# A change to a kernel

A Trainium2 kernel in Tile for eight cores. Each change is traced through the code before it is run; then its result is given, and at the end why.

## The inputs

From the reference program:

~~~python
kernel_name = 'mk_adj_preln_d2_adj_r2_8fb99b'
~~~

The reference program's inputs, by name, type and shape, before any split over the cores:

~~~text
x: bfloat16 [2048, 256]
adj: bfloat16 [2048, 2048]
L0_gnn_W_sa: bfloat16 [256, 256]
L0_gnn_a_sa: bfloat16 [1, 512]
L0_gnn_W_gcnb: bfloat16 [256, 256]
L0_gnn_b_gcnb: bfloat16 [256]
L0_gnn_Wa: bfloat16 [1, 512]
L0_gnn_ba: bfloat16 [1]
L0_gnn_Wb: bfloat16 [1, 512]
L0_gnn_bb: bfloat16 [1]
L1_gnn_weight: bfloat16 [256, 256]
L1_gnn_bias: bfloat16 [256]
L1_gnn_node_w: bfloat16 [256, 1]
L1_gnn_edge_w: bfloat16 [256, 256]
~~~

## The kernel

This version passes the check below.

~~~python
from concourse import mybir
from concourse.masks import make_identity
A = mybir.AluOpType
F = mybir.ActivationFunctionType
E = mybir.EngineType
f32 = mybir.dt.float32
bf = mybir.dt.bfloat16
X = mybir.AxisListType.X
NEG = -9000000000000000.0
def input_shard_spec():
    eight = ("core_a", "core_b", "hbm")
    return {"x": (eight, None), "adj": (eight, None)}
def kernel(tc, ins, outs):
    with tc.manual_schedule(engines={E.PE, E.DVE, E.Activation, E.Pool, E.SP}):
        emit(tc, ins, outs)
def emit(tc, ins, outs):
    nc = tc.nc
    out = outs[0]
    V, S, G, T = nc.vector, nc.scalar, nc.gpsimd, nc.tensor
    sp, ac = nc.sync, nc.scalar
    with tc.sbuf_pool(name="sb", bufs=1) as sb, tc.sbuf_pool(name="wk", bufs=2) as wk, tc.psum_pool(
        name="ps", bufs=1
    ) as ps:
        def bank(b, shape, dt, name):
            return ps.tile(list(shape), dt, name=name, offset=2048 * b)
        def late(dma, after):
            tc.add_manual_dep(
                dma.ins,
                after.ins.name,
                mybir.DependencyInfo(mybir.DependencyClass.Sync, mybir.DependencyReason.DATA),
                reason="keep the DMA engines free for the exchange",
            )
        sra = sb.tile([128, 8, 2], f32, name="sra")
        h0a = [sb.tile([128, 8, 256], bf, name=f"h0a{t}") for t in range(2)]
        hwa = sb.tile([128, 8, 516], bf, name="hwa")
        kTa = [sb.tile([128, 8, 256], bf, name=f"kTa{t}") for t in range(2)]
        supa = [sb.tile([128, 8, 129], f32, name=f"supa{t}") for t in range(2)]
        oa = [sb.tile([128, 8, 256], bf, name=f"oa{t}") for t in range(2)]
        xb = sb.tile([128, 2, 256], bf, name="xb")
        sp.dma_start(out=xb[:], in_=ins["x"][:, :].rearrange("(t p) d -> p t d", p=128))
        Wsa = sb.tile([128, 2, 256], bf, name="Wsa")
        sp.dma_start(out=Wsa[:], in_=ins["L0_gnn_W_sa"][:, :].rearrange("(k p) h -> p k h", p=128))
        rowA = sb.tile([4, 128], bf, name="rowA")
        sp.dma_start(out=rowA[:], in_=ins["L0_gnn_a_sa"][:, :].rearrange("o (r c) -> (o r) c", c=128))
        adj = sb.tile([128, 2, 2048], bf, name="adj")
        adjv = ins["adj"][:, :].rearrange("(t p) j -> p t j", p=128)
        for h in range(2):
            sp.dma_start(out=adj[:, :, h * 1024 : h * 1024 + 1024], in_=adjv[:, :, h * 1024 : h * 1024 + 1024])
        rowB = sb.tile([10, 128], bf, name="rowB")
        sp.dma_start(out=rowB[0:4, :], in_=ins["L0_gnn_Wa"][:, :].rearrange("o (r c) -> (o r) c", c=128))
        sp.dma_start(out=rowB[4:8, :], in_=ins["L0_gnn_Wb"][:, :].rearrange("o (r c) -> (o r) c", c=128))
        sp.dma_start(out=rowB[8:10, :], in_=ins["L1_gnn_node_w"][:, :].rearrange("(r c) o -> (r o) c", c=128))
        brow = sb.tile([1, 258], bf, name="brow")
        sp.dma_start(out=brow[:, 0:256], in_=ins["L0_gnn_b_gcnb"][:].unsqueeze(0))
        sp.dma_start(out=brow[:, 256:257], in_=ins["L0_gnn_ba"][:].unsqueeze(0))
        sp.dma_start(out=brow[:, 257:258], in_=ins["L0_gnn_bb"][:].unsqueeze(0))
        half = sb.tile([128, 2], f32, name="half")
        V.memset(half[:], -0.5)
        ones = sb.tile([128, 128], bf, name="ones")
        V.memset(ones[:], 1.0)
        onesf = sb.tile([128, 128], f32, name="onesf")
        V.memset(onesf[:], 1.0)
        tbl = sb.tile([128, 2], f32, name="tbl")
        S.activation(tbl[:], half[:], F.Exp)
        idn = sb.tile([128, 128], bf, name="idn")
        make_identity(nc, idn[:])
        cc_ctx = tc.collective(
            replica_groups=[list(range(8))],
            shared_outs=[t[:] for t in (sra, *h0a, hwa, *kTa, *supa, *oa)],
            sems=10,
        )
        with cc_ctx as cc:
            def bcast(i, dst, src):
                inc = cc.remote_dma_broadcast_einops(dst, src, remote_sem=cc.sems[i], repeat="R p f -> S p R f")
                cc.wait_inc(cc.sems[i], inc, acquire=[dst])
                return cc.last_trigger
            def spin(dst, n):
                for _ in range(n):
                    T.matmul(dst, lhsT=ones[:], rhs=ones[:, 0:1].to_broadcast([128, 512]), start=True, stop=True)
            warm = bank(0, [128, 512], f32, "warm")
            spin(warm[:], 6)
            st = sb.tile([128, 2, 6], f32, name="st")
            mv = sb.tile([128, 2, 2], f32, name="mv")
            ve = sb.tile([128, 2], f32, name="ve")
            r0 = sb.tile([128, 2], f32, name="r0")
            for t in range(2):
                V.bn_stats(st[:, t], xb[:, t])
            for t in range(2):
                V.bn_aggr(mv[:, t], st[:, t])
            V.tensor_scalar(ve[:], mv[:, :, 1], 1e-5, None, A.add)
            G.tensor_tensor(r0[:], ve[:], half[:], A.pow)
            hc = sb.tile([128, 2, 256], f32, name="hc")
            h0 = sb.tile([128, 2, 256], bf, name="h0")
            for t in range(2):
                V.tensor_scalar(hc[:, t], xb[:, t], mv[:, t, 0:1], 0.0, A.subtract, A.max)
            ctp = bank(2, [128, 4], bf, "ctp")
            T.transpose(ctp[:], rowA[:], idn[0:4, 0:4])
            colA = sb.tile([128, 4], bf, name="colA")
            S.copy(colA[:], ctp[:])
            wtp = bank(1, [128, 2, 256], bf, "wtp")
            for hk in range(2):
                for dk in range(2):
                    T.transpose(wtp[:, hk, dk * 128 : dk * 128 + 128], Wsa[:, dk, hk * 128 : hk * 128 + 128], idn[:])
            WsT = sb.tile([128, 2, 256], bf, name="WsT")
            S.copy(WsT[:], wtp[:])
            spin(warm[:], 1)
            wrp = bank(3, [128, 256], f32, "wrp")
            for hk in range(2):
                T.matmul(
                    wrp[:],
                    lhsT=colA[:, 2 + hk : 3 + hk].to_broadcast([128, 128]),
                    rhs=WsT[:, hk],
                    start=hk == 0,
                    stop=hk == 1,
                )
            wlp = bank(6, [128, 2], f32, "wlp")
            for dk in range(2):
                for hk in range(2):
                    T.matmul(
                        wlp[:, dk : dk + 1],
                        lhsT=WsT[:, hk, dk * 128 : dk * 128 + 128],
                        rhs=colA[:, hk : hk + 1],
                        start=hk == 0,
                        stop=hk == 1,
                    )
            adjT = sb.tile([128, 16, 256], bf, name="adjT")
            adp = []
            def adj_tr(q):
                adp.append(bank((4, 1, 6, 7)[q], [128, 4, 256], bf, f"adp{q}"))
                for jj in range(4):
                    J = 2 * (4 * (q // 2) + jj) + q % 2
                    for t in range(2):
                        T.transpose(adp[q][:, jj, t * 128 : t * 128 + 128], adj[:, t, J * 128 : J * 128 + 128], idn[:])
            S.activation(h0[:, 0], hc[:, 0], F.Copy, scale=r0[:, 0:1])
            V.tensor_scalar(h0[:, 1], hc[:, 1], r0[:, 1:2], None, A.mult)
            raw = sb.tile([128, 2], f32, name="raw")
            srm = sb.tile([128, 2], f32, name="srm")
            for t in range(2):
                junk = wk.tile([128, 256], f32, name="junk")
                V.tensor_tensor_reduce(junk[:], hc[:, t], wrp[:], 1.0, 0.0, A.mult, A.add, raw[:, t : t + 1])
            whi = sb.tile([128, 2], bf, name="whi")
            V.tensor_copy(whi[:], wlp[:])
            V.tensor_tensor(srm[:], raw[:], r0[:], A.mult)
            wlo = sb.tile([128, 2], bf, name="wlo")
            V.tensor_tensor(wlo[:], wlp[:], whi[:], A.subtract)
            bcast(0, sra[:], srm[:])
            for t in range(2):
                bcast(1 + t, h0a[t][:], h0[:, t])
            htp = bank(2, [128, 2, 256], bf, "htp")
            for t in (1, 0):
                for k in range(2):
                    T.transpose(htp[:, k, t * 128 : t * 128 + 128], h0[:, t, k * 128 : k * 128 + 128], idn[:])
            hT = sb.tile([128, 2, 256], bf, name="hT")
            S.copy(hT[:], htp[:])
            adj_tr(0)
            slp = bank(5, [128, 256], f32, "slp")
            n = 0
            for k in range(2):
                for w in (whi, wlo):
                    T.matmul(slp[:], lhsT=w[:, k : k + 1].to_broadcast([128, 128]), rhs=hT[:, k], start=n == 0, stop=n == 3)
                    n += 1
            bjo = sb.tile([128, 2], f32, name="bjo")
            S.activation(bjo[:], srm[:], F.Exp, scale=-0.01)
            slb = sb.tile([128, 256], f32, name="slb")
            S.copy(slb[:], slp[:])
            V.tensor_copy(adjT[:, 0:4], adp[0][:])
            adj_tr(1)
            hwp = bank(3, [128, 2, 256], f32, "hwp")
            for t in range(2):
                for k in range(2):
                    T.matmul(hwp[:, t], lhsT=hT[:, k, t * 128 : t * 128 + 128], rhs=Wsa[:, k], start=k == 0, stop=k == 1)
            slc = bank(0, [128, 2], f32, "slc")
            for t in range(2):
                n = 0
                for k in range(2):
                    for w in (whi, wlo):
                        T.matmul(
                            slc[:, t : t + 1],
                            lhsT=hT[:, k, t * 128 : t * 128 + 128],
                            rhs=w[:, k : k + 1],
                            start=n == 0,
                            stop=n == 3,
                        )
                        n += 1
            adj_tr(2)
            hw = sb.tile([128, 2, 258], bf, name="hw")
            for c in range(2):
                G.tensor_copy(hw[:, :, 256 + c], bjo[:])
            S.copy(adjT[:, 4:8], adp[1][:])
            for t in range(2):
                mark = S.activation(hw[:, t, 0:256], hwp[:, t], F.Copy, scale=bjo[:, t : t + 1])
            epb = sb.tile([128, 2], f32, name="epb")
            S.activation(epb[:], slc[:], F.Exp, scale=0.01)
            hwv = hwa[:].rearrange("p r (t f) -> p r t f", t=2)
            Wgx = sb.tile([128, 2, 258], bf, name="Wgx")
            late(sp.dma_start(out=Wgx[:, :, 0:256], in_=ins["L0_gnn_W_gcnb"][:, :].rearrange("(k p) h -> p k h", p=128)), mark)
            Ew = sb.tile([128, 2, 256], bf, name="Ew")
            sp.dma_start(out=Ew[:], in_=ins["L1_gnn_edge_w"][:, :].rearrange("(k p) h -> p k h", p=128))
            Wt = sb.tile([128, 2, 256], bf, name="Wt")
            sp.dma_start(out=Wt[:], in_=ins["L1_gnn_weight"][:, :].rearrange("(k p) h -> p k h", p=128))
            biasb = sb.tile([128, 256], bf, name="biasb")
            sp.dma_start(out=biasb[:], in_=ins["L1_gnn_bias"][:].partition_broadcast(128))
            ET = sb.tile([128, 16, 256], bf, name="ET")
            BIG = 1.0e9
            nms, zts = [], []
            def nm_g(g):
                nm = wk.tile([128, 4, 256], bf, name="nm")
                V.tensor_scalar(nm[:], adjT[:, g * 4 : g * 4 + 4], 0.0, BIG, A.is_equal, A.mult)
                nms.append(nm)
                zts.append(wk.tile([128, 4, 256], f32, name="zt", bufs=3))
            def sr_col(g, jj):
                return sra[:, 4 * (g // 2) + jj, g % 2 : g % 2 + 1]
            def z_g(g, lo, hi):
                for jj in range(lo, hi):
                    V.scalar_tensor_tensor(zts[g][:, jj], slb[:], sr_col(g, jj), nms[g][:, jj], A.add, A.max)
            zps = {}
            def z_pool_a(g, jj):
                zps[g] = wk.tile([128, 256], f32, name="zp")
                G.tensor_scalar(zps[g][:], slb[:], sr_col(g, jj), 0.0, A.add, A.max)
            def z_pool_b(g, jj):
                G.tensor_tensor(zts[g][:, jj], zps[g][:], nms[g][:, jj], A.add)
            def exp_g(g):
                S.activation(ET[:, g * 4 : g * 4 + 4], zts[g][:], F.Exp, scale=-0.99)
            agg = bank(0, [128, 512], f32, "agg")
            def t_mm(g):
                t = g % 2
                for rr in range(4):
                    r = 4 * (g // 2) + rr
                    for k in range(2):
                        T.matmul(
                            agg[:, k * 256 : k * 256 + 256],
                            lhsT=h0a[t][:, r, k * 128 : k * 128 + 128],
                            rhs=adjT[:, g * 4 + rr],
                            start=g == 0 and rr == 0 and k == 0,
                            stop=g == 3 and rr == 3 and k == 1,
                        )
            ctb = bank(2, [128, 10], bf, "ctb")
            nm_g(0)
            z_pool_a(1, 3)
            bcast(3, hwa[:], hw[:].rearrange("p t f -> p (t f)"))
            z_g(0, 0, 4)
            t_mm(0)
            adj_tr(3)
            nm_g(1)
            z_pool_b(1, 3)
            z_pool_a(2, 3)
            exp_g(0)
            z_g(1, 0, 3)
            t_mm(1)
            S.copy(adjT[:, 8:12], adp[2][:])
            V.tensor_copy(adjT[:, 12:16], adp[3][:])
            nm_g(2)
            z_pool_b(2, 3)
            z_pool_a(3, 3)
            exp_g(1)
            z_g(2, 0, 3)
            t_mm(2)
            nm_g(3)
            z_pool_b(3, 3)
            exp_g(2)
            z_g(3, 0, 3)
            t_mm(3)
            V.tensor_scalar(epb[:], epb[:], 1e-5, None, A.mult)
            T.transpose(ctb[:], rowB[:], idn[0:10, 0:10])
            TT = sb.tile([128, 2, 256], bf, name="TT")
            S.copy(TT[:], agg[:].rearrange("p (k i) -> p k i", k=2))
            exp_g(3)
            colB = sb.tile([128, 10], bf, name="colB")
            V.tensor_copy(colB[:], ctb[:])
            for k in range(2):
                V.tensor_copy(Wgx[:, k, 256:258], colB[:, k : 5 + k : 4])
            nmask = sb.tile([128, 2, 2048], bf, name="nmask")
            V.tensor_scalar(nmask[:, 0], adj[:, 0], 0.0, NEG, A.is_le, A.mult)
            xh = sb.tile([128, 2, 256], f32, name="xh")
            V.tensor_scalar(xh[:], xb[:], 0.5, None, A.add)
            xa = [bank((1, 4)[t], [128, 257], f32, f"xa{t}") for t in range(2)]
            def u_mm(ti, lo, hi):
                for Q in range(lo, hi):
                    q = Q // 4
                    r, tj = 4 * (q // 2) + Q % 4, q % 2
                    T.matmul(
                        xa[ti][:],
                        lhsT=ET[:, Q, ti * 128 : ti * 128 + 128],
                        rhs=hwv[:, r, tj, 0:257],
                        start=Q == 0,
                        stop=Q == 15,
                    )
            atts, xbss, cas = [], [], []
            def xb_mm(t):
                xbp = bank(2 + t, [128, 258], f32, f"xbp{t}")
                for k in range(2):
                    T.matmul(xbp[:], lhsT=TT[:, k, t * 128 : t * 128 + 128], rhs=Wgx[:, k], start=k == 0, stop=False)
                T.matmul(xbp[:], lhsT=ones[0:1, 0:128], rhs=brow[:], start=False, stop=False)
                for k in range(2):
                    T.matmul(
                        xbp[:, 256:258],
                        lhsT=hT[:, k, t * 128 : t * 128 + 128],
                        rhs=colB[:, 2 + k : 7 + k : 4],
                        start=False,
                        stop=k == 1,
                    )
                return xbp
            u_mm(0, 0, 12)
            xbps = [xb_mm(0), xb_mm(1)]
            u_mm(0, 12, 16)
            for t in range(2):
                att = sb.tile([128, 2], f32, name=f"att{t}")
                S.activation(att[:], xbps[t][:, 256:258], F.Tanh, scale=0.5)
                atts.append(att)
            for t in range(2):
                V.tensor_scalar(atts[t][:], atts[t][:], 0.5, 0.5, A.mult, A.add)
            for t in range(2):
                xbs = sb.tile([128, 256], f32, name=f"xbs{t}")
                V.tensor_scalar(xbs[:], xbps[t][:, 0:256], atts[t][:, 1:2], None, A.mult)
                xbss.append(xbs)
            u_mm(1, 0, 16)
            etp = bank(6, [128, 2, 256], bf, "etp")
            for hk in range(2):
                for dk in range(2):
                    T.transpose(etp[:, hk, dk * 128 : dk * 128 + 128], Ew[:, dk, hk * 128 : hk * 128 + 128], idn[:])
            EwT = sb.tile([128, 2, 256], bf, name="EwT")
            M = sb.tile([128, 2, 256], bf, name="M")
            mps = bank(7, [128, 512], f32, "mps")
            def m_mm():
                for dk in range(2):
                    for hk in range(2):
                        T.matmul(
                            mps[:, dk * 256 : dk * 256 + 256],
                            lhsT=EwT[:, hk, dk * 128 : dk * 128 + 128],
                            rhs=EwT[:, hk],
                            start=hk == 0,
                            stop=hk == 1,
                        )
            x1 = sb.tile([128, 2, 256], f32, name="x1")
            x1b = sb.tile([128, 2, 256], f32, name="x1b")
            h1 = sb.tile([128, 2, 256], bf, name="h1")
            h1T = sb.tile([128, 2, 2, 128], bf, name="h1T")
            gT = sb.tile([128, 2, 2, 128], bf, name="gT")
            sup = [sb.tile([128, 129], f32, name=f"sup{t}") for t in range(2)]
            y = sb.tile([128, 2, 256], f32, name="y")
            th = sb.tile([128, 2, 256], f32, name="th")
            st1 = sb.tile([128, 2, 6], f32, name="st1")
            mv1 = sb.tile([128, 2, 2], f32, name="mv1")
            ve1 = sb.tile([128, 2], f32, name="ve1")
            r1 = sb.tile([128, 2], f32, name="r1")
            c1 = sb.tile([128, 2, 256], f32, name="c1")
            ca = sb.tile([128, 2, 2], f32, name="ca")
            def tail_y(t):
                V.scalar_tensor_tensor(y[:, t], xa[t][:, 0:256], ca[:, t, 1:2], xbss[t][:], A.mult, A.add)
                S.activation(th[:, t], y[:, t], F.Tanh, scale=0.5)
            def tail_x(t):
                V.scalar_tensor_tensor(x1[:, t], th[:, t], 0.5, xh[:, t], A.mult, A.add)
                V.bn_stats(st1[:, t], x1[:, t])
                V.bn_aggr(mv1[:, t], st1[:, t])
                V.tensor_scalar(ve1[:, t : t + 1], mv1[:, t, 1:2], 1e-5, None, A.add)
                G.tensor_tensor(r1[:, t : t + 1], ve1[:, t : t + 1], half[:, 0:1], A.pow)
                V.tensor_scalar(c1[:, t], x1[:, t], mv1[:, t, 0:1], 0.0, A.subtract, A.max)
            def tail_h(t):
                V.tensor_scalar(h1[:, t], c1[:, t], r1[:, t : t + 1], None, A.mult)
                h1p = bank((0, 5)[t], [128, 2, 128], bf, f"h1p{t}")
                for k in range(2):
                    T.transpose(h1p[:, k], h1[:, t, k * 128 : k * 128 + 128], idn[:])
                return h1p
            def tail_t(t, h1p):
                V.tensor_copy(h1T[:, t], h1p[:])
                bcast(4 + t, kTa[t][:], h1T[:, t].rearrange("p k i -> p (k i)"))
            def tail_c(t):
                V.tensor_tensor(ca[:, t, 0:1], xa[t][:, 256:257], epb[:, t : t + 1], A.add)
                V.reciprocal(ca[:, t, 0:1], ca[:, t, 0:1])
                V.tensor_tensor(ca[:, t, 1:2], ca[:, t, 0:1], atts[t][:, 0:1], A.mult)
            def tail_g(t):
                gp = bank(2 + t, [128, 2, 128], f32, f"gp{t}")
                for dk in range(2):
                    for k in range(2):
                        T.matmul(gp[:, dk], lhsT=M[:, k, dk * 128 : dk * 128 + 128], rhs=h1T[:, t, k], start=k == 0, stop=k == 1)
                S.copy(gT[:, t], gp[:])
            def tail_s(t):
                sup_p = bank(6 + t, [128, 257], f32, f"supp{t}")
                for k in range(2):
                    T.matmul(sup_p[:, 0:256], lhsT=h1T[:, t, k], rhs=Wt[:, k], start=k == 0, stop=k == 1)
                for k in range(2):
                    T.matmul(sup_p[:, 256:257], lhsT=h1T[:, t, k], rhs=colB[:, 8 + k : 9 + k], start=k == 0, stop=k == 1)
                S.copy(sup[t][:, 0:128].bitcast(bf), sup_p[:, 0:256])
                S.copy(sup[t][:, 128:129], sup_p[:, 256:257])
            tail_c(0)
            tail_y(0)
            S.copy(EwT[:], etp[:])
            tail_x(0)
            m_mm()
            S.copy(M[:], mps[:].rearrange("p (k d) -> p k d", k=2))
            tail_c(1)
            hp0 = tail_h(0)
            tail_y(1)
            tail_t(0, hp0)
            tail_x(1)
            tail_g(0)
            tail_s(0)
            idle = bank(1, [128, 512], f32, "idle")
            spin(idle[:], 3)
            hp1 = tail_h(1)
            tail_t(1, hp1)
            tail_g(1)
            tail_s(1)
            V.tensor_scalar(nmask[:, 1], adj[:, 1], 0.0, NEG, A.is_le, A.mult)
            bcast(6, supa[0][:], sup[0][:])
            bcast(7, supa[1][:], sup[1][:])
            for t in range(2):
                G.tensor_tensor(x1b[:, t], x1[:, t], biasb[:], A.add)
            mx = sb.tile([128, 2, 2], f32, name="mx")
            nmx = sb.tile([128, 2, 2], f32, name="nmx")
            sm = sb.tile([128, 2, 2], f32, name="sm")
            na = sb.tile([128, 2], f32, name="na")
            eps, ems, Ps, pts, PTs = {}, {}, {}, {}, {}
            o_ps = [None, None]
            def l1_e(t, c):
                ep = bank((4, 0)[t], [128, 2, 512], f32, f"ep{t}{c}")
                for q in range(2):
                    for k in range(2):
                        T.matmul(
                            ep[:, q],
                            lhsT=gT[:, t, k],
                            rhs=kTa[c][:, q * 4 : q * 4 + 4, k * 128 : k * 128 + 128],
                            start=k == 0,
                            stop=k == 1,
                        )
                eps[t, c] = ep
            def l1_max(t, c):
                em = wk.tile([128, 1024], f32, name="em")
                mk = nmask[:, t].rearrange("p (r u i) -> p r u i", u=2, i=128)[:, :, c]
                V.tensor_tensor_reduce(
                    em[:].rearrange("p (r i) -> p r i", i=128),
                    eps[t, c][:].rearrange("p q (r i) -> p (q r) i", i=128),
                    mk,
                    1.0,
                    -3.0e38,
                    A.add,
                    A.max,
                    mx[:, t, c : c + 1],
                )
                V.tensor_scalar(nmx[:, t, c : c + 1], mx[:, t, c : c + 1], -1.0, None, A.mult)
                ems[t, c] = em
            def l1_exp(t, c):
                P = wk.tile([128, 1024], bf, name="P")
                S.activation(P[:], ems[t, c][:], F.Exp, bias=nmx[:, t, c : c + 1], accum_out=sm[:, t, c : c + 1])
                Ps[t, c] = P
            def l1_tr(t, c):
                pt = bank(2 + t, [128, 8, 128], bf, f"pt{t}{c}")
                for r in range(8):
                    T.transpose(pt[:, r], Ps[t, c][:, r * 128 : r * 128 + 128], idn[:])
                pts[t, c] = pt
            def l1_pt(t, c):
                PT = wk.tile([128, 8, 128], bf, name="PT")
                aT = adjT[:].rearrange("p (h u r) i -> p u h r i", h=2, u=2)[:, c, :, :, t * 128 : t * 128 + 128]
                V.tensor_tensor(
                    PT[:].rearrange("p (h r) i -> p h r i", h=2),
                    pts[t, c][:].rearrange("p (h r) i -> p h r i", h=2),
                    aT,
                    A.mult,
                )
                PTs[t, c] = PT
            def l1_av(t, c):
                if o_ps[t] is None:
                    o_ps[t] = bank(6 + t, [128, 2, 256], f32, f"ops{t}")
                sv = supa[c][:, :, 0:128].bitcast(bf)
                for r in range(8):
                    T.matmul(o_ps[t][:, c], lhsT=PTs[t, c][:, r], rhs=sv[:, r], start=r == 0, stop=r == 7)
            lg = sb.tile([128, 2, 8], f32, name="lg")
            lm = sb.tile([128, 1], f32, name="lm")
            gm = sb.tile([1, 1], f32, name="gm")
            ngm = sb.tile([128, 1], f32, name="ngm")
            le = sb.tile([128, 16], f32, name="le")
            ls = sb.tile([128, 1], f32, name="ls")
            oe = sb.tile([128, 2], f32, name="oe")
            lr = sb.tile([128, 1], f32, name="lr")
            idf = sb.tile([128, 128], f32, name="idf")
            G.tensor_copy(idf[:], idn[:])
            wsm = sb.tile([128, 2, 6], f32, name="wsm")
            def wsl(t):
                return (wsm[:, t, a:b] for a, b in ((0, 1), (1, 3), (3, 5), (5, 6)))
            def l1_w(t):
                m, w, ws, den = wsl(t)
                V.tensor_tensor(m, nmx[:, t, 0:1], nmx[:, t, 1:2], A.min)
                S.activation(w, mx[:, t], F.Exp, bias=m)
                V.tensor_tensor(ws, w, sm[:, t], A.mult)
                V.tensor_tensor(den, ws[:, 0:1], ws[:, 1:2], A.add)
                V.reciprocal(den, den)
            def l1_n(t):
                m, w, ws, den = wsl(t)
                V.tensor_scalar(w, w, den, na[:, t : t + 1], A.mult, A.mult)
            def l1_out(t):
                w = wsm[:, t, 1:3]
                acc = wk.tile([128, 256], f32, name="acc")
                V.scalar_tensor_tensor(acc[:], o_ps[t][:, 0], w[:, 0:1], x1b[:, t], A.mult, A.add)
                ob = wk.tile([128, 256], bf, name="ob")
                V.scalar_tensor_tensor(ob[:], o_ps[t][:, 1], w[:, 1:2], acc[:], A.mult, A.add)
                bcast(8 + t, oa[t][:], ob[:])
                ov = out[:, :].rearrange("(r u p) d -> p r u d", r=8, u=2)
                sp.dma_start(out=ov[:, :, t], in_=oa[t][:])
            l1_e(0, 0)
            l1_max(0, 0)
            l1_exp(0, 0)
            l1_e(1, 0)
            l1_max(1, 0)
            l1_exp(1, 0)
            l1_e(0, 1)
            l1_tr(0, 0)
            l1_max(0, 1)
            l1_exp(0, 1)
            l1_pt(0, 0)
            l1_e(1, 1)
            l1_tr(1, 0)
            l1_max(1, 1)
            l1_exp(1, 1)
            l1_pt(1, 0)
            l1_tr(0, 1)
            l1_av(0, 0)
            l1_pt(0, 1)
            for t in range(2):
                V.tensor_copy(lg[:, t], supa[t][:, :, 128])
            V.reduce_max(lm[:], lg[:].rearrange("p t r -> p (t r)"), X)
            lmp = bank(4, [1, 128], f32, "lmp")
            l1_tr(1, 1)
            T.transpose(lmp[:], lm[:], idf[:])
            l1_av(0, 1)
            V.tensor_reduce(gm[:], lmp[:], X, A.max, negate=True)
            l1_pt(1, 1)
            gmp = bank(0, [128, 1], f32, "gmp")
            T.matmul(gmp[:], lhsT=onesf[0:1, :], rhs=gm[:], start=True, stop=True)
            l1_av(1, 0)
            V.tensor_copy(ngm[:], gmp[:])
            S.activation(le[:], lg[:].rearrange("p t r -> p (t r)"), F.Exp, bias=ngm[:], accum_out=ls[:])
            for t in range(2):
                S.activation(oe[:, t : t + 1], sup[t][:, 128:129], F.Exp, bias=ngm[:])
            l1_w(0)
            l1_w(1)
            lsp = bank(4, [128, 1], f32, "lsp")
            T.matmul(lsp[:], lhsT=onesf[:], rhs=ls[:], start=True, stop=True)
            l1_av(1, 1)
            V.reciprocal(lr[:], lsp[:])
            V.tensor_scalar(na[:], oe[:], lr[:], None, A.mult)
            l1_n(0)
            l1_n(1)
            l1_out(0)
            l1_out(1)
~~~

## The check

Each version is built for the chip and then run in the instruction-level simulator with its race detector on. The run must end, and the outputs must be finite and agree with the reference within bounds. A version can fail by a data race, a semaphore race, a deadlock, NaN or inf, wrong values, a read of memory that it has not written, or a refusal by the build. The simulator fills memory that was never written with NaN and refuses most reads of bytes that still belong to an earlier tile. Tile gives a tile its slot at its first write; tiles of one tag take their slots in the order in which the code first writes them, while other ready work may be reordered; a deadlock over slots is found when the kernel is built. The race detector takes semaphore waits and drains, with what follows from them, as order. Queue order serves between TensorE's matmuls and transposes, except in the row-tile case below; on another engine it does not order a compute instruction's write after an earlier compute instruction's read, whatever the distance. It also counts as data races, when nothing orders them, two engines on one PSUM bank and 32-partition quadrant, reads included; two matmuls from different row tiles of one tiling mode into one bank and quadrant; and two Pool instructions in which different Q7 cores both read or both write the same 16 partitions, the cores being counted from each operand's start partition. A wait on an engine's compute instruction covers its earlier compute instructions. Most reads of SBUF or PSUM bytes last written under another tensor's name are refused, padding included.

## Change 1, to the kernel above

~~~diff
--- before.py
+++ after.py
@@ -78,7 +78,7 @@
                 for _ in range(n):
                     T.matmul(dst, lhsT=ones[:], rhs=ones[:, 0:1].to_broadcast([128, 512]), start=True, stop=True)
             warm = bank(0, [128, 512], f32, "warm")
-            spin(warm[:], 6)
+            spin(warm[:], 5)
             st = sb.tile([128, 2, 6], f32, name="st")
             mv = sb.tile([128, 2, 2], f32, name="mv")
             ve = sb.tile([128, 2], f32, name="ve")
@@ -93,16 +93,16 @@
             h0 = sb.tile([128, 2, 256], bf, name="h0")
             for t in range(2):
                 V.tensor_scalar(hc[:, t], xb[:, t], mv[:, t, 0:1], 0.0, A.subtract, A.max)
+            wtp = [bank(1 + 4 * hk, [128, 256], bf, f"wtp{hk}") for hk in range(2)]
+            WsT = sb.tile([128, 2, 256], bf, name="WsT")
+            for hk in range(2):
+                for dk in range(2):
+                    T.transpose(wtp[hk][:, dk * 128 : dk * 128 + 128], Wsa[:, dk, hk * 128 : hk * 128 + 128], idn[:])
+                S.copy(WsT[:, hk], wtp[hk][:])
             ctp = bank(2, [128, 4], bf, "ctp")
             T.transpose(ctp[:], rowA[:], idn[0:4, 0:4])
             colA = sb.tile([128, 4], bf, name="colA")
-            S.copy(colA[:], ctp[:])
-            wtp = bank(1, [128, 2, 256], bf, "wtp")
-            for hk in range(2):
-                for dk in range(2):
-                    T.transpose(wtp[:, hk, dk * 128 : dk * 128 + 128], Wsa[:, dk, hk * 128 : hk * 128 + 128], idn[:])
-            WsT = sb.tile([128, 2, 256], bf, name="WsT")
-            S.copy(WsT[:], wtp[:])
+            V.tensor_copy(colA[:], ctp[:])
             spin(warm[:], 1)
             wrp = bank(3, [128, 256], f32, "wrp")
             for hk in range(2):
@@ -135,14 +135,15 @@
             V.tensor_scalar(h0[:, 1], hc[:, 1], r0[:, 1:2], None, A.mult)
             raw = sb.tile([128, 2], f32, name="raw")
             srm = sb.tile([128, 2], f32, name="srm")
+            whi = sb.tile([128, 2], bf, name="whi")
+            wlo = sb.tile([128, 2], bf, name="wlo")
             for t in range(2):
                 junk = wk.tile([128, 256], f32, name="junk")
                 V.tensor_tensor_reduce(junk[:], hc[:, t], wrp[:], 1.0, 0.0, A.mult, A.add, raw[:, t : t + 1])
-            whi = sb.tile([128, 2], bf, name="whi")
-            V.tensor_copy(whi[:], wlp[:])
+                if t == 0:
+                    V.tensor_copy(whi[:], wlp[:])
+            V.tensor_tensor(wlo[:], wlp[:], whi[:], A.subtract)
             V.tensor_tensor(srm[:], raw[:], r0[:], A.mult)
-            wlo = sb.tile([128, 2], bf, name="wlo")
-            V.tensor_tensor(wlo[:], wlp[:], whi[:], A.subtract)
             bcast(0, sra[:], srm[:])
             for t in range(2):
                 bcast(1 + t, h0a[t][:], h0[:, t])
@@ -169,7 +170,7 @@
             for t in range(2):
                 for k in range(2):
                     T.matmul(hwp[:, t], lhsT=hT[:, k, t * 128 : t * 128 + 128], rhs=Wsa[:, k], start=k == 0, stop=k == 1)
-            slc = bank(0, [128, 2], f32, "slc")
+            slc = bank(2, [128, 2], f32, "slc")
             for t in range(2):
                 n = 0
                 for k in range(2):
@@ -183,6 +184,7 @@
                         )
                         n += 1
             adj_tr(2)
+            adj_tr(3)
             hw = sb.tile([128, 2, 258], bf, name="hw")
             for c in range(2):
                 G.tensor_copy(hw[:, :, 256 + c], bjo[:])
@@ -240,7 +242,6 @@
             bcast(3, hwa[:], hw[:].rearrange("p t f -> p (t f)"))
             z_g(0, 0, 4)
             t_mm(0)
-            adj_tr(3)
             nm_g(1)
             z_pool_b(1, 3)
             z_pool_a(2, 3)
@@ -270,7 +271,7 @@
             for k in range(2):
                 V.tensor_copy(Wgx[:, k, 256:258], colB[:, k : 5 + k : 4])
             nmask = sb.tile([128, 2, 2048], bf, name="nmask")
-            V.tensor_scalar(nmask[:, 0], adj[:, 0], 0.0, NEG, A.is_le, A.mult)
+            V.tensor_scalar(nmask[:, 0], adj[:, 0], 0.0, -NEG, A.is_le, A.mult)
             xh = sb.tile([128, 2, 256], f32, name="xh")
             V.tensor_scalar(xh[:], xb[:], 0.5, None, A.add)
             xa = [bank((1, 4)[t], [128, 257], f32, f"xa{t}") for t in range(2)]
@@ -303,21 +304,19 @@
             u_mm(0, 0, 12)
             xbps = [xb_mm(0), xb_mm(1)]
             u_mm(0, 12, 16)
-            for t in range(2):
+            def xbs_t(t):
                 att = sb.tile([128, 2], f32, name=f"att{t}")
                 S.activation(att[:], xbps[t][:, 256:258], F.Tanh, scale=0.5)
+                V.tensor_scalar(att[:], att[:], 0.5, 0.5, A.mult, A.add)
                 atts.append(att)
-            for t in range(2):
-                V.tensor_scalar(atts[t][:], atts[t][:], 0.5, 0.5, A.mult, A.add)
-            for t in range(2):
                 xbs = sb.tile([128, 256], f32, name=f"xbs{t}")
-                V.tensor_scalar(xbs[:], xbps[t][:, 0:256], atts[t][:, 1:2], None, A.mult)
+                V.tensor_scalar(xbs[:], xbps[t][:, 0:256], att[:, 1:2], None, A.mult)
                 xbss.append(xbs)
-            u_mm(1, 0, 16)
             etp = bank(6, [128, 2, 256], bf, "etp")
             for hk in range(2):
                 for dk in range(2):
                     T.transpose(etp[:, hk, dk * 128 : dk * 128 + 128], Ew[:, dk, hk * 128 : hk * 128 + 128], idn[:])
+            u_mm(1, 0, 16)
             EwT = sb.tile([128, 2, 256], bf, name="EwT")
             M = sb.tile([128, 2, 256], bf, name="M")
             mps = bank(7, [128, 512], f32, "mps")
@@ -350,30 +349,37 @@
                 S.activation(th[:, t], y[:, t], F.Tanh, scale=0.5)
             def tail_x(t):
                 V.scalar_tensor_tensor(x1[:, t], th[:, t], 0.5, xh[:, t], A.mult, A.add)
+            def tail_b(t):
                 V.bn_stats(st1[:, t], x1[:, t])
+            def tail_a(t):
                 V.bn_aggr(mv1[:, t], st1[:, t])
+            def tail_v(t):
                 V.tensor_scalar(ve1[:, t : t + 1], mv1[:, t, 1:2], 1e-5, None, A.add)
                 G.tensor_tensor(r1[:, t : t + 1], ve1[:, t : t + 1], half[:, 0:1], A.pow)
+            def tail_m(t):
                 V.tensor_scalar(c1[:, t], x1[:, t], mv1[:, t, 0:1], 0.0, A.subtract, A.max)
             def tail_h(t):
                 V.tensor_scalar(h1[:, t], c1[:, t], r1[:, t : t + 1], None, A.mult)
-                h1p = bank((0, 5)[t], [128, 2, 128], bf, f"h1p{t}")
+                h1p = bank((0, 1)[t], [128, 2, 128], bf, f"h1p{t}")
                 for k in range(2):
                     T.transpose(h1p[:, k], h1[:, t, k * 128 : k * 128 + 128], idn[:])
                 return h1p
             def tail_t(t, h1p):
                 V.tensor_copy(h1T[:, t], h1p[:])
                 bcast(4 + t, kTa[t][:], h1T[:, t].rearrange("p k i -> p (k i)"))
-            def tail_c(t):
-                V.tensor_tensor(ca[:, t, 0:1], xa[t][:, 256:257], epb[:, t : t + 1], A.add)
-                V.reciprocal(ca[:, t, 0:1], ca[:, t, 0:1])
-                V.tensor_tensor(ca[:, t, 1:2], ca[:, t, 0:1], atts[t][:, 0:1], A.mult)
+            def tail_c(t, i):
+                if i == 0:
+                    V.tensor_tensor(ca[:, t, 0:1], xa[t][:, 256:257], epb[:, t : t + 1], A.add)
+                elif i == 1:
+                    V.reciprocal(ca[:, t, 0:1], ca[:, t, 0:1])
+                else:
+                    V.tensor_tensor(ca[:, t, 1:2], ca[:, t, 0:1], atts[t][:, 0:1], A.mult)
             def tail_g(t):
                 gp = bank(2 + t, [128, 2, 128], f32, f"gp{t}")
                 for dk in range(2):
                     for k in range(2):
                         T.matmul(gp[:, dk], lhsT=M[:, k, dk * 128 : dk * 128 + 128], rhs=h1T[:, t, k], start=k == 0, stop=k == 1)
-                S.copy(gT[:, t], gp[:])
+                S.activation(gT[:, t], gp[:], F.Copy, scale=-1.0)
             def tail_s(t):
                 sup_p = bank(6 + t, [128, 257], f32, f"supp{t}")
                 for k in range(2):
@@ -382,48 +388,52 @@
                     T.matmul(sup_p[:, 256:257], lhsT=h1T[:, t, k], rhs=colB[:, 8 + k : 9 + k], start=k == 0, stop=k == 1)
                 S.copy(sup[t][:, 0:128].bitcast(bf), sup_p[:, 0:256])
                 S.copy(sup[t][:, 128:129], sup_p[:, 256:257])
-            tail_c(0)
+            xbs_t(0)
+            for i in range(3):
+                tail_c(0, i)
             tail_y(0)
+            xbs_t(1)
             S.copy(EwT[:], etp[:])
             tail_x(0)
             m_mm()
+            tail_b(0)
+            tail_c(1, 0)
+            tail_a(0)
+            tail_c(1, 1)
+            tail_v(0)
+            tail_c(1, 2)
+            tail_m(0)
+            tail_y(1)
             S.copy(M[:], mps[:].rearrange("p (k d) -> p k d", k=2))
-            tail_c(1)
             hp0 = tail_h(0)
-            tail_y(1)
+            tail_x(1)
             tail_t(0, hp0)
-            tail_x(1)
+            tail_b(1)
+            tail_a(1)
+            tail_v(1)
+            tail_m(1)
             tail_g(0)
             tail_s(0)
             idle = bank(1, [128, 512], f32, "idle")
             spin(idle[:], 3)
-            hp1 = tail_h(1)
-            tail_t(1, hp1)
-            tail_g(1)
-            tail_s(1)
-            V.tensor_scalar(nmask[:, 1], adj[:, 1], 0.0, NEG, A.is_le, A.mult)
-            bcast(6, supa[0][:], sup[0][:])
-            bcast(7, supa[1][:], sup[1][:])
-            for t in range(2):
-                G.tensor_tensor(x1b[:, t], x1[:, t], biasb[:], A.add)
+            V.tensor_scalar(nmask[:, 1], adj[:, 1], 0.0, -NEG, A.is_le, A.mult)
             mx = sb.tile([128, 2, 2], f32, name="mx")
-            nmx = sb.tile([128, 2, 2], f32, name="nmx")
-            sm = sb.tile([128, 2, 2], f32, name="sm")
+            sm = sb.tile([128, 2, 3], f32, name="sm")
             na = sb.tile([128, 2], f32, name="na")
             eps, ems, Ps, pts, PTs = {}, {}, {}, {}, {}
             o_ps = [None, None]
-            def l1_e(t, c):
-                ep = bank((4, 0)[t], [128, 2, 512], f32, f"ep{t}{c}")
-                for q in range(2):
-                    for k in range(2):
-                        T.matmul(
-                            ep[:, q],
-                            lhsT=gT[:, t, k],
-                            rhs=kTa[c][:, q * 4 : q * 4 + 4, k * 128 : k * 128 + 128],
-                            start=k == 0,
-                            stop=k == 1,
-                        )
-                eps[t, c] = ep
+            def l1_e(t, c, part=range(4)):
+                if part[0] == 0:
+                    eps[t, c] = bank((4, 0)[t], [128, 2, 512], f32, f"ep{t}{c}")
+                for i in part:
+                    q, k = divmod(i, 2)
+                    T.matmul(
+                        eps[t, c][:, q],
+                        lhsT=gT[:, t, k],
+                        rhs=kTa[c][:, q * 4 : q * 4 + 4, k * 128 : k * 128 + 128],
+                        start=k == 0,
+                        stop=k == 1,
+                    )
             def l1_max(t, c):
                 em = wk.tile([128, 1024], f32, name="em")
                 mk = nmask[:, t].rearrange("p (r u i) -> p r u i", u=2, i=128)[:, :, c]
@@ -432,22 +442,31 @@
                     eps[t, c][:].rearrange("p q (r i) -> p (q r) i", i=128),
                     mk,
                     1.0,
-                    -3.0e38,
+                    3.0e38,
                     A.add,
-                    A.max,
+                    A.min,
                     mx[:, t, c : c + 1],
                 )
-                V.tensor_scalar(nmx[:, t, c : c + 1], mx[:, t, c : c + 1], -1.0, None, A.mult)
                 ems[t, c] = em
             def l1_exp(t, c):
                 P = wk.tile([128, 1024], bf, name="P")
-                S.activation(P[:], ems[t, c][:], F.Exp, bias=nmx[:, t, c : c + 1], accum_out=sm[:, t, c : c + 1])
                 Ps[t, c] = P
-            def l1_tr(t, c):
-                pt = bank(2 + t, [128, 8, 128], bf, f"pt{t}{c}")
-                for r in range(8):
-                    T.transpose(pt[:, r], Ps[t, c][:, r * 128 : r * 128 + 128], idn[:])
-                pts[t, c] = pt
+                pieces = 2 if (t, c) == (1, 1) else 1
+                w = 1024 // pieces
+                for i in range(pieces):
+                    S.activation(
+                        P[:, i * w : i * w + w],
+                        ems[t, c][:, i * w : i * w + w],
+                        F.Exp,
+                        scale=-1.0,
+                        bias=mx[:, t, c : c + 1],
+                        accum_out=sm[:, t, c + i : c + i + 1],
+                    )
+            def l1_tr(t, c, lo=0, hi=8):
+                if lo == 0:
+                    pts[t, c] = bank(2 + t, [128, 8, 128], bf, f"pt{t}{c}")
+                for r in range(lo, hi):
+                    T.transpose(pts[t, c][:, r], Ps[t, c][:, r * 128 : r * 128 + 128], idn[:])
             def l1_pt(t, c):
                 PT = wk.tile([128, 8, 128], bf, name="PT")
                 aT = adjT[:].rearrange("p (h u r) i -> p u h r i", h=2, u=2)[:, c, :, :, t * 128 : t * 128 + 128]
@@ -457,13 +476,22 @@
                     aT,
                     A.mult,
                 )
-                PTs[t, c] = PT
+                PTs[t, c] = [PT[:, r] for r in range(8)]
+            def l1_last(t, c):
+                PTs[t, c] = []
+                for h in range(2):
+                    pt = bank((2 + t, 4)[h], [128, 4, 128], bf, f"ptl{h}")
+                    for r in range(4):
+                        T.transpose(pt[:, r], Ps[t, c][:, h * 512 + r * 128 : h * 512 + r * 128 + 128], idn[:])
+                    PT = sb.tile([128, 4, 128], bf, name=f"PTl{h}")
+                    V.tensor_tensor(PT[:], pt[:], adjT[:, h * 8 + c * 4 : h * 8 + c * 4 + 4, t * 128 : t * 128 + 128], A.mult)
+                    PTs[t, c] += [PT[:, r] for r in range(4)]
             def l1_av(t, c):
                 if o_ps[t] is None:
                     o_ps[t] = bank(6 + t, [128, 2, 256], f32, f"ops{t}")
                 sv = supa[c][:, :, 0:128].bitcast(bf)
                 for r in range(8):
-                    T.matmul(o_ps[t][:, c], lhsT=PTs[t, c][:, r], rhs=sv[:, r], start=r == 0, stop=r == 7)
+                    T.matmul(o_ps[t][:, c], lhsT=PTs[t, c][r], rhs=sv[:, r], start=r == 0, stop=r == 7)
             lg = sb.tile([128, 2, 8], f32, name="lg")
             lm = sb.tile([128, 1], f32, name="lm")
             gm = sb.tile([1, 1], f32, name="gm")
@@ -479,66 +507,82 @@
                 return (wsm[:, t, a:b] for a, b in ((0, 1), (1, 3), (3, 5), (5, 6)))
             def l1_w(t):
                 m, w, ws, den = wsl(t)
-                V.tensor_tensor(m, nmx[:, t, 0:1], nmx[:, t, 1:2], A.min)
-                S.activation(w, mx[:, t], F.Exp, bias=m)
-                V.tensor_tensor(ws, w, sm[:, t], A.mult)
+                V.tensor_tensor(m, mx[:, t, 0:1], mx[:, t, 1:2], A.min)
+                S.activation(w, mx[:, t], F.Exp, scale=-1.0, bias=m)
+                if t == 1:
+                    V.tensor_tensor(sm[:, t, 1:2], sm[:, t, 1:2], sm[:, t, 2:3], A.add)
+                V.tensor_tensor(ws, w, sm[:, t, 0:2], A.mult)
                 V.tensor_tensor(den, ws[:, 0:1], ws[:, 1:2], A.add)
                 V.reciprocal(den, den)
             def l1_n(t):
                 m, w, ws, den = wsl(t)
                 V.tensor_scalar(w, w, den, na[:, t : t + 1], A.mult, A.mult)
+            accs = {}
+            def l1_acc(t):
+                w = wsm[:, t, 1:3]
+                accs[t] = wk.tile([128, 256], f32, name="acc")
+                V.scalar_tensor_tensor(accs[t][:], o_ps[t][:, 0], w[:, 0:1], x1b[:, t], A.mult, A.add)
             def l1_out(t):
                 w = wsm[:, t, 1:3]
-                acc = wk.tile([128, 256], f32, name="acc")
-                V.scalar_tensor_tensor(acc[:], o_ps[t][:, 0], w[:, 0:1], x1b[:, t], A.mult, A.add)
                 ob = wk.tile([128, 256], bf, name="ob")
-                V.scalar_tensor_tensor(ob[:], o_ps[t][:, 1], w[:, 1:2], acc[:], A.mult, A.add)
+                V.scalar_tensor_tensor(ob[:], o_ps[t][:, 1], w[:, 1:2], accs[t][:], A.mult, A.add)
+                ov = out[:, :].rearrange("(r u p) d -> p r u d", r=8, u=2)
                 bcast(8 + t, oa[t][:], ob[:])
-                ov = out[:, :].rearrange("(r u p) d -> p r u d", r=8, u=2)
                 sp.dma_start(out=ov[:, :, t], in_=oa[t][:])
-            l1_e(0, 0)
+            l1_e(0, 0, [0])
+            hp1 = tail_h(1)
+            tail_t(1, hp1)
+            l1_e(0, 0, [1, 2])
+            tail_g(1)
+            l1_e(0, 0, [3])
+            tail_s(1)
+            bcast(6, supa[0][:], sup[0][:])
+            bcast(7, supa[1][:], sup[1][:])
+            for t in range(2):
+                G.tensor_tensor(x1b[:, t], x1[:, t], biasb[:], A.add)
             l1_max(0, 0)
             l1_exp(0, 0)
             l1_e(1, 0)
             l1_max(1, 0)
             l1_exp(1, 0)
+            l1_tr(0, 0)
+            l1_pt(0, 0)
             l1_e(0, 1)
-            l1_tr(0, 0)
             l1_max(0, 1)
             l1_exp(0, 1)
-            l1_pt(0, 0)
             l1_e(1, 1)
             l1_tr(1, 0)
             l1_max(1, 1)
             l1_exp(1, 1)
             l1_pt(1, 0)
-            l1_tr(0, 1)
-            l1_av(0, 0)
-            l1_pt(0, 1)
             for t in range(2):
                 V.tensor_copy(lg[:, t], supa[t][:, :, 128])
             V.reduce_max(lm[:], lg[:].rearrange("p t r -> p (t r)"), X)
+            l1_av(0, 0)
             lmp = bank(4, [1, 128], f32, "lmp")
-            l1_tr(1, 1)
             T.transpose(lmp[:], lm[:], idf[:])
-            l1_av(0, 1)
             V.tensor_reduce(gm[:], lmp[:], X, A.max, negate=True)
-            l1_pt(1, 1)
+            l1_tr(0, 1)
+            l1_pt(0, 1)
             gmp = bank(0, [128, 1], f32, "gmp")
             T.matmul(gmp[:], lhsT=onesf[0:1, :], rhs=gm[:], start=True, stop=True)
-            l1_av(1, 0)
             V.tensor_copy(ngm[:], gmp[:])
             S.activation(le[:], lg[:].rearrange("p t r -> p (t r)"), F.Exp, bias=ngm[:], accum_out=ls[:])
             for t in range(2):
                 S.activation(oe[:, t : t + 1], sup[t][:, 128:129], F.Exp, bias=ngm[:])
             l1_w(0)
-            l1_w(1)
-            lsp = bank(4, [128, 1], f32, "lsp")
+            l1_last(1, 1)
+            l1_av(0, 1)
+            lsp = bank(0, [128, 1], f32, "lsp")
             T.matmul(lsp[:], lhsT=onesf[:], rhs=ls[:], start=True, stop=True)
-            l1_av(1, 1)
             V.reciprocal(lr[:], lsp[:])
             V.tensor_scalar(na[:], oe[:], lr[:], None, A.mult)
             l1_n(0)
+            l1_acc(0)
+            l1_out(0)
+            l1_av(1, 0)
+            l1_w(1)
             l1_n(1)
-            l1_out(0)
+            l1_acc(1)
+            l1_av(1, 1)
             l1_out(1)
~~~

### Trace

1. The hunks in order.
   - Spin count 6 to 5, warm, bank 0.
   - `wtp` split into two tiles in banks 1 and 5, with a copy per half; the `colA` copy moves to VectorE.
   - `whi`/`wlo` reordered (wlp, bank 6).
   - `slc` bank 0 to bank 2.
   - `adj_tr(3)` moved ahead of `t_mm(0)` (bank 7).
   - `nmask` sign positive, both halves; half 1 emitted earlier.
   - `xbs_t` per t; `etp` ahead of `u_mm(1)`.
   - Tail split into b/a/v/m pieces; `h1p1` bank 5 to bank 1; `gT` negated.
   - `nmx` removed; `sm` becomes [128,2,3]; the reduction becomes min.
   - `l1_e` in parts, interleaved with the t=1 tail; `l1_exp(1,1)` in two pieces.
   - `l1_last` with `ptl0/1` (banks 3, 4) and `PTl0/1`; PTs become lists.
   - `l1_acc` split off; `lsp` bank 4 to bank 0; final order changed.

2. First PSUM part. `wtp0` in bank 1 is read by `S.copy(WsT[:, hk], ...)`, and bank 1 is next written by `adp1`, emitted later. `wtp1` in bank 5 is next followed by `slp`, after its copy. Each half is 256 bf16 = 512 B, and both dk transposes write before the copy that reads them. `ctp` [128,4] bf in bank 2 is read by VectorE, which may read bf16 from PSUM, and `colA` is written in SBUF before `wrp`. Could that copy block VectorE in a cycle? VectorE waits for `ctp` on TensorE, which waits only for DMAs, the identity and the earlier `ones` memset. No return edge exists.

3. `whi` is copied at t==0, before `wlo` subtracts it. `wlp` has one PSUM operand and `whi` is in SBUF, so the one-PSUM-input limit holds. `adp2` in bank 6 follows both readers in code order.

4. `slc` in bank 2: the preceding owner is `htp`, read by `S.copy(hT...)`, which slc's own operand hT requires. Its reader is `epb`; the next owner is `ctb`, transposed after `t_mm(3)`. Bank 0 now goes from `warm` to `agg` directly, both written by TensorE, with nothing reading warm. `adp3` in bank 7 has no earlier owner; its reader is `V.tensor_copy(adjT[:, 12:16], ...)`, before `t_mm(3)`. `mps` comes much later.

5. Tail cycle on VectorE/ScalarE? ScalarE order: tanh att0, th0, tanh att1, EwT copy, th1, M copy. VectorE: att0, xbs0, three tail_c(0), y0, att1, xbs1, x1(0), stats. th0 waits for y0, which waits for att0; att1 waits for ScalarE after th0; x1(0) waits for th0. Every edge points back in code order. `tail_c(1,2)` reads `atts[1]`, appended in `xbs_t(1)`; `tail_y(1)` reads `xbss[1]`, also there. `ve1`, `r1` and `c1` for t=0 precede `tail_h(0)`; those for t=1 precede `tail_h(1)`. `etp` is complete before the EwT copy, and `m_mm` follows.

6. Banks around the interleave. `l1_e(0,0,[0])` opens ep00, [128,2,512] f32 = 4096 B, banks 4 and 5. Bank 4 held `xa1`, last read by `tail_y(1)`; bank 5 held `slp`, copied long before. `h1p1` would now collide in bank 5, but it uses bank 1, previously `idle`, which has only TensorE writes. ep10 takes banks 0 and 1 after `tail_t` read both h1p tiles.
   Parts: i=0 gives q0,k0 start; i=1 q0,k1 stop; i=2 q1,k0 start; then `tail_g(1)` writes bank 3; i=3 q1,k1 adds. Does a start in between clear bank 5? By the Trainium skill on PSUM, a `first_mm` clears only the bank it writes; `gp1` is in bank 3 and `h1p1` in bank 1. Part 3 adds onto live bits.

7. Does waiting for kTa[0] before `tail_h(1)` on TensorE close a loop between cores? `bcast(4)` is issued by `tail_t(0)`, before any core's `l1_e(0,0,[0])`, and needs nothing of `tail_h(1)`. Every core therefore sends 4 before needing it. Broadcasts 5, 6 and 7 keep their order and follow. No cycle. The inside of `tc.collective` is not printed; sems 0 to 9 keep one use each.

8. Signs. gT is negated, so ep = -e. em = -e + mask with mask 0 or +9e15. `A.min` from 3.0e38 gives mx = -max(e). P = exp(-em + mx) = exp(e - mask - max). m = min(mx) = -max overall, and w = exp(-mx + m) = exp(max_c - max). A fully masked chunk has mx near 9e15 and w = 0, as the old form gave. Is any half of nmask still negative? Both writers use `-NEG`, and `nmask[:, 1]` is written before `l1_max(1, 0)`. Values agree.

9. `sm`: t=0 writes columns 0 and 1; t=1 writes 0, then pieces c+i = 1 and 2. `l1_w(1)` sums column 2 into column 1; `l1_w(0)` reads only 0:2. The unwritten sm[:,0,2] is never read.

10. Rings of two in `wk`. em: (0,1) reuses (0,0) after exp(0,0), and (1,1) reuses (1,0) after exp(1,0); both readers are emitted first. P: (0,1) needs `l1_tr(0,0)`, now before `l1_e(0,1)`; (1,1) needs `l1_tr(1,0)`, before `l1_exp(1,1)`. PT order: (0,0), (1,0), (0,1); the third needs `l1_av(0,0)`, printed before `l1_pt(0,1)`. The fourth went to `sb`, 2 × 1024 B. acc and ob have two uses each. No slot waits for later code.

11. Late banks. pt00 in bank 2 follows gp0's copy; pt01 follows `l1_pt(0,0)`. pt10 in bank 3 is read by `l1_pt(1,0)` before `ptl0`. lmp in bank 4 follows `l1_max(0,1)`; `ptl1` in bank 4 follows the `gm` reduction of lmp. gmp in bank 0 follows `l1_max(1,1)`; lsp follows the `ngm` copy.
   Indices of `l1_last`: P columns h*512 + r*128 are rank 4h+r. adjT was filled with q = 2h+c at q*4+jj, that is h*8+c*4+jj, matching the slice. The PTs list gives ranks 0..7 for `sv[:, r]`.

12. Bank 7: `l1_acc(1)` reads `o_ps[1][:, 0]` and then `l1_av(1,1)` writes column block 1 of the same bank. Can they collide? The tile is one tensor and Tile serializes a same-bank pair of two engines, so TensorE waits for the read. Its start flag clears bits, not data, and block 0 is already consumed. For t=0, both av calls precede `l1_acc(0)`. `l1_acc(1)` needs `l1_w(1)` and `l1_n(1)`, which need sm, na and ScalarE, none of them depending on `l1_av(1,1)`; no cycle.

13. Operand legality: the activation Copy with scale -1.0 from PSUM to bf16 SBUF is ordinary; the min reduction keeps shapes and has one PSUM input. GpSimd gets no PSUM operand; x1b is written before `l1_acc`. The output broadcasts keep 8 then 9, with the same store after each.

14. Weighing: no certain fault was met. The riskiest new access is the bank 7 read by `l1_acc(1)` beside `l1_av(1, 1)`, closed by code order on one tile with same-bank serialization; next is the split ep00 group, closed by `bank((0, 1)[t], ...)` for h1p1. The residue is whether the builder takes the min accumulator. The forecast is a pass.

Verdict before the run: it passes the check (chance of passing: 88 in 100).

### Result

The version passed the check.

## Why change 1 passed

A near version deadlocked:

~~~text
concourse.bass_interp.DeadlockException: Deadlock detected!
Tile h1p1_531 (needed by I-532, InstMatmult from kernel.py::365) is waiting for a slot of tag 'offset=10240 bytes=2048 bufs=1 align_bytes=32' of pool 'ps' (bufs=1); live tiles on the bytes of that tag's free slots: ep00_528.
If tiles on the same bytes must be live at the same time, give one of them other bytes, for example with offset= or a larger ring window.
Core 0, ins I-533, InstMatmult from kernel.py::365 deadlocked waiting for instruction I-532, InstMatmult from kernel.py::365 to start in instruction I-533
[cut]
~~~

From that version to this one:

~~~diff
--- before.py
+++ after.py
@@ -361,5 +361,5 @@
             def tail_h(t):
                 V.tensor_scalar(h1[:, t], c1[:, t], r1[:, t : t + 1], None, A.mult)
-                h1p = bank((0, 5)[t], [128, 2, 128], bf, f"h1p{t}")
+                h1p = bank((0, 1)[t], [128, 2, 128], bf, f"h1p{t}")
                 for k in range(2):
                     T.transpose(h1p[:, k], h1[:, t, k * 128 : k * 128 + 128], idn[:])
~~~

The near version broke at the score tile opened before the second half of the tail. `l1_e(0, 0, [0])` is emitted first and gives `ep00` its slot: for t=0 it is `bank((4, 0)[t], [128, 2, 512], f32, ...)`, 4096 bytes from offset 8192, so banks 4 and 5. It stays live until `l1_max(0, 0)`, emitted after `tail_h(1)`, `tail_t(1, hp1)`, `tail_g(1)` and `tail_s(1)`.

`tail_h(1)` therefore allocates `h1p1` while `ep00` is live. The line that keeps this right is `bank((0, 1)[t], [128, 2, 128], bf, ...)`: bank 1, whose earlier tile `idle` is only written by `spin(idle[:], 3)`.

The near version had `(0, 5)[t]`. Its message names offset 10240, which is 5 × 2048, and the live tile `ep00_528`. `h1p1` waited for `ep00` to be released, while the later accesses of `ep00`, `l1_e(0, 0, [1, 2])`, `[3]` and `l1_max(0, 0)`, come after the `h1p1` transposes in code order; the message shows the next instruction, I-533, waiting for I-532 to start. The rule comes from the message: tiles live together need different bytes. In the kernel before the change bank 5 was safe because `l1_e(0, 0)` followed `tail_t(1, hp1)`.

On a chip. No chip run of this version is shown, and a pass in the simulator leaves that open.

The trace in hindsight. The forecast was right. Step 6 decided it: it places `ep00` in banks 4 and 5 and says that `h1p1` "would now collide in bank 5, but it uses bank 1". That is the near version's deadlock and its cure.

Step 12 is right that `l1_acc(1)` and `l1_av(1,1)` share bank 7 and that Tile orders them.

The pass settles the doubt of step 14: the builder takes the `A.min` accumulation of `l1_max`. Step 7 rested on collective code that is not printed, and the pass bears out that no core waits in a circle there.

To carry over. When the first write of a multi-bank PSUM tile is moved ahead of other work, list every tile first written between that write and its last reader and check that none that overlaps its bytes has to be written before that last reader can run.
